# A change to a kernel

A Trainium2 kernel in raw Bass. Each change is traced through the code before it is run; then its result is given, and at the end why.

## The inputs

The reference program's inputs, by name, type and shape:

~~~text
L0_attn_data: float32 [4, 512, 512]
L0_attn_mask: int32 [512, 512]
L0_attn_weight: float32 [512, 512]
L0_attn_bias: float32 [512]
L0_ffn_c1_w: float32 [16, 512]
L0_ffn_c2_w: float32 [1792, 16]
L0_ffn_w1: float32 [1792, 512]
L0_ffn_w2t: float32 [1792, 512]
L1_attn_Wqkv: float32 [512, 384]
L1_attn_bqkv: float32 [384]
L1_attn_Wo: float32 [128, 512]
L1_attn_bo: float32 [512]
L1_ffn_base_w: float32 [512, 512]
L1_ffn_base_b: float32 [512]
L1_ffn_A: float32 [64, 512]
L1_ffn_B: float32 [16, 512, 64]
L1_ffn_router_w: float32 [16, 512]
~~~

## The kernel

This version passes the check below. Parts that the changes do not touch are left out, as marked.

~~~python
from contextlib import ExitStack
import concourse.bass as bass
import numpy as np
from concourse import mybir
P = 128
BANK = 512
ALU = mybir.AluOpType
ACT = mybir.ActivationFunctionType
AX = mybir.AxisListType
F32 = mybir.dt.float32
F32R = mybir.dt.float32r
BF16 = mybir.dt.bfloat16
# ... lines 13 to 32 left out
    out: bass.AP,
    experts: int,
):
# ... lines 36 to 42 stand in the diff
    SEG = 32
    KD = D // P
    TT = S // P
    CH = B
    PIECES = -(-INTER // BANK)
    PW = [min(BANK, INTER - p * BANK) for p in range(PIECES)]
    KE = E * R // P
# ... lines 50 to 55 left out
    x_rows = x_in.rearrange("b (t p) d -> b p t d", p=P)
# ... lines 57 to 64 left out
    with ctx:
        def sem(name):
            return ctx.enter_context(nc.semaphore(name))
# ... lines 68 to 70 left out
            def take(self, name, shape, dt=F32):
                t = nc.alloc_sbuf_tensor_at(name, shape, dt, offset=self.end)
                size = int(np.prod(shape[1:])) * mybir.dt.size(dt)
                self.end += -(-size // 32) * 32
                return t
        def raw_at(name, shape, offset):
            return nc.alloc_sbuf_tensor_at(name, shape, F32, offset=offset)
        def phase(at):
            return -(-at // BANK) * BANK
        few = Span(-(-nc.sbuf_base // 64) * 64)
        ident = few.take("ident", [P, P])
        ident_bf = few.take("ident_bf", [P, P], BF16)
        restart = few.take("restart", [P, BANK], BF16)
        restart_e = few.take("restart_e", [P, TT * E])
# ... lines 85 to 90 stand in the diff
        comb = few.take("comb", [P, TT, E])
        gate_p = few.take("gate_p", [P, TT, E])
        is_top = few.take("is_top", [P, TT, E])
        top_cnt = few.take("top_cnt", [P, TT, E])
        top_w = few.take("top_w", [P, 2, TT, E])
        row_a = few.take("row_a", [P, TT])
        top_p = few.take("top_p", [P, 2, TT])
        s_max = few.take("s_max", [P, TT])
        s_neg = few.take("s_neg", [P, TT])
        p_sum = few.take("p_sum", [P, TT])
        p_inv = few.take("p_inv", [P, TT])
        seg_top = few.take("seg_top", [P, BANK // SEG])
        both = Span(phase(few.end))
        x_tile = both.take("x_tile", [P, TT, D])
# ... lines 105 to 107 left out
        xT_hi = both.take("xT_hi", [P, KD, S], F32R)
        xT_lo = both.take("xT_lo", [P, KD, S], F32R)
# ... lines 110 to 112 left out
        c1_stack = span_c.take("c1_stack", [P, KD, P], F32R)
        c1_nat = span_c.take("c1_nat", [P, KD, RANK])
        span_s = Span(phase(span_c.end))
        ws_hi = span_s.take("ws_hi", [P, KD, D], F32R)
        ws_raw = raw_at("ws_raw", [P, KD, D], span_s.end)
        ws_lo = span_s.take("ws_lo", [P, KD, D], F32R)
# ... lines 119 to 126 left out
        w1_hi_t = span_1h.take("w1_hi_t", [P, IT, KD, P], F32R)
        span_1l = Span(span_1h.end)
        w1_raw = raw_at("w1_raw", [P, IT, KD, P], span_1l.end)
        w1_lo_t = span_1l.take("w1_lo_t", [P, IT, KD, P], F32R)
# ... lines 131 to 136 left out
        base_hi = next_1h.take("base_hi", [P, KD, D], F32R)
        base_raw = raw_at("base_raw", [P, KD, D], next_1l.end)
        base_lo = next_1l.take("base_lo", [P, KD, D], F32R)
# ... lines 140 to 142 left out
        prod_hi = next_1h.take("prod_hi", [P, KE, S], F32R)
        prod = raw_at("prod", [P, KE, S], next_1l.end)
        prod_lo = next_1l.take("prod_lo", [P, KE, S], F32R)
# ... lines 146 to 148 left out
        b_hi = next_2h.take("b_hi", [P, KE, D], F32R)
        b_raw = raw_at("b_raw", [P, KE, D], next_2l.end)
        b_lo = next_2l.take("b_lo", [P, KE, D], F32R)
        pT_hi = next_2h.take("pT_hi", [P, TT, S], F32R)
        pT_lo = next_2l.take("pT_lo", [P, TT, S], F32R)
# ... lines 154 to 170 left out
        probs = rest_t.take("probs", [P, TT, S])
# ... lines 172 to 175 left out
        v_lo = rest_t.take("v_lo", [P, TT, DH], F32R)
        assert max(phase(max(span_t.end, before_h.end)) + D * 4, rest_t.end) <= nc.sbuf_usable_end
        banks = [ctx.enter_context(nc.psum_tensor(f"bank{i}", [P, BANK], F32)) for i in range(8)]
# ... lines 179 to 185 stand in the diff
        ld_moments = sem("ld_moments")
        ld_res = sem("ld_res")
        st_rows = sem("st_rows")
        ld_c1 = sem("ld_c1")
# ... lines 190 to 192 left out
        ld_w1 = [sem(f"ld_w1_{i}") for i in range(IT)]
# ... lines 194 to 200 left out
        c1_zero = sem("c1_zero")
        c1_hi = sem("c1_hi")
        c1_split = sem("c1_split")
        c2_zero = sem("c2_zero")
        c2_hi = sem("c2_hi")
        c2_split = sem("c2_split")
        ws_hi_done = sem("ws_hi_done")
        ws_split = sem("ws_split")
        w1_hi = sem("w1_hi")
        w1_lo = sem("w1_lo")
        w2_hi = sem("w2_hi")
        w2_lo = sem("w2_lo")
        mask_sum = sem("mask_sum")
        mask_cnt = sem("mask_cnt")
        mask_on = sem("mask_on")
# ... lines 216 to 221 stand in the diff
        xn_ready = sem("xn_ready")
        xT_tr = sem("xT_tr")
        xT_hi_done = sem("xT_hi_done")
# ... lines 225 to 238 left out
        up_done = sem("up_done")
# ... lines 240 to 277 left out
        p_hi_done = sem("p_hi_done")
        p_split = sem("p_split")
# ... lines 280 to 286 left out
        y_read = sem("y_read")
        o_done = sem("o_done")
        o_read = sem("o_read")
        end_y_done = sem("end_y_done")
# ... lines 291 to 298 left out
        def transpose_rows(pe, g, tt):
            pe.wait_ge(xn_ready, g * TT + tt + 1)
# ... lines 301 to 304 left out
        def rows_hi(act, g, tt):
            act.wait_ge(xT_tr, (0 if opens(g) else g - CH + 1) * TT + tt + 1)
            nc.scalar.activation(xT_hi[:, :, tt * P:(tt + 1) * P],
                                 rows_bank(g, tt)[:].rearrange("p (k t) -> p k t", k=KD), ACT.Copy).then_inc(xT_hi_done, 1)
        def rows_lo(dve, g, tt):
            dve.wait_ge(xT_hi_done, g * TT + tt + 1)
            cols = slice(tt * P, (tt + 1) * P)
            nc.vector.tensor_tensor(xT_lo[:, :, cols], rows_bank(g, tt)[:].rearrange("p (k t) -> p k t", k=KD),
                                    xT_hi[:, :, cols].bitcast(F32), ALU.subtract).then_inc(xT_done, 1)
        def rows_stats(dve, g, tt):
            if tt == 0:
                dve.wait_ge(ld_x, g * 16 + 16)
            nc.vector.bn_stats(bn[:, tt, :], x_tile[:, tt, :]).then_inc(stats_in, 1)
        def rows_moments():
            for tt in range(TT):
# ... lines 320 to 341 stand in the diff
            act.wait_ge(xn_ready, g * KD + k + 1)
            nc.scalar.activation(xT_hi[:, k, :], x_tile[:, k, :], ACT.Copy).then_inc(xT_hi_done, 1)
        def turned_lo(dve, g, k):
            dve.wait_ge(xT_hi_done, g * KD + k + 1)
            nc.vector.tensor_tensor(xT_lo[:, k, :], x_tile[:, k, :], xT_hi[:, k, :].bitcast(F32), ALU.subtract).then_inc(xT_done, 1)
        def gate(gp, g, tt):
            gp.wait_ge(silu_done, g * TT + tt + 1)
            nc.gpsimd.tensor_tensor(g_tile[:, tt, :], g_tile[:, tt, :], s_tile[:, tt, :], ALU.mult).then_inc(s_free, 1)
            if tt == 0:
                gp.wait_ge(ld_res, g * 16 + 16)
            gp.wait_ge(s_free, g * TT + tt + 1 + TT)
            nc.gpsimd.tensor_tensor(g_tile[:, tt, :], g_tile[:, tt, :], x_res[:, tt, :], ALU.add).then_inc(rows_done, 1)
        def half(i):
            return slice(i * D // 2, (i + 1) * D // 2)
        def rows(tt):
            return slice(tt * P, (tt + 1) * P)
# ... lines 358 to 361 left out
        def three(dst, pairs, start=True, stop=True):
            mms = [(a, b) for ah, al, bh, bl in pairs for a, b in ((ah, bh), (ah, bl), (al, bh))]
            for n, (a, b) in enumerate(mms):
                last = nc.tensor.matmul(dst, a, b, start=(start and n == 0), stop=(stop and n == len(mms) - 1))
            return last
# ... lines 367 to 369 left out
        c2_f = first[:].bitcast(F32).rearrange("p a t n -> p (a t n)")[:, 0:INTER]
        C2_PARTS = [slice(0, BANK), slice(BANK, INTER)]
        up = [banks[0], banks[1]]
        acc = [banks[2 + tt] for tt in range(TT)]
        sel = banks[6]
        mask_bank = banks[5]
# ... lines 376 to 406 stand in the diff
                sp.dma_start(w2_raw[:, it - 2], w2[it - 2]).then_inc(ld_w2[it - 2], 16)
                if it == 4:
                    sp.dma_start(bias_a[:], b_s0.rearrange("(a n) -> a n", a=1).to_broadcast([P, D])).then_inc(ld_bias, 16)
            def turn(c, p, tt):
                sp.wait_ge(sel_count, c * NSEL + p * TT + tt + 1)
                sp.sem_inc(turns, 1)
                sp.dma_start_transpose(first[:, p % 2, 0:PW[p] // P, rows(tt)], counts[:, tt, 0:PW[p]])\
# ... lines 414 to 417 left out
            def next_b(i):
                part = slice(i * KE // 2, (i + 1) * KE // 2)
                sp.wait_ge(down_done, (CH - 1) * IT + part.stop)
                sp.dma_start(b_raw[:, part, :], lora_b[:, part, :]).then_inc(ld_b[i], 16)
            def next_rows(c, source):
                sp.wait_ge(xT_done, c * TT + TT)
                sp.dma_start(x_tile[:], source).then_inc(ld_x, 16)
                sp.dma_start(x_res[:], x_rows[c]).then_inc(ld_res, 16)
            def next_row(c, tt):
                if tt:
                    sp.wait_ge(stats_in, (c + 1) * TT + tt)
                else:
                    sp.wait_ge(xn_ready, c * TT + TT)
                sp.dma_start(row[:], x_rows[c + 1][:, tt, :]).then_inc(ld_row, 16)
            def moments_out(c):
                sp.wait_ge(rstd_step, c * 2 + 4)
                with nc.allow_non_contiguous_dma(reason="one column for each tile"):
                    sp.dma_start(moments_of[0], mean_var[:, :, 0]).then_inc(st_moments, 16)
                    sp.dma_start(moments_of[1], rstd[:]).then_inc(st_moments, 16)
            def moments_in(c):
                sp.wait_ge(st_moments, c * 32 + 32)
                sp.dma_start(bias_b[:], moments[0:1, :].to_broadcast([P, S])).then_inc(ld_moments, 16)
                sp.dma_start(row[:], moments[1:2, :].to_broadcast([P, S])).then_inc(ld_moments, 16)
            def chunk(c, source, last):
# ... lines 442 to 454 left out
                if last:
                    sp.wait_ge(s_biased, CH * TT)
                    sp.dma_start(bias_a[:], bo.rearrange("(a n) -> a n", a=1).to_broadcast([P, D])).then_inc(ld_bo, 16)
                    sp.wait_ge(xn_ready, CH * TT)
# ... lines 459 to 461 left out
                for tt in range(TT):
# ... lines 463 to 465 left out
                    if last and tt == 0:
                        sp.wait_ge(up_done, (CH - 1) * IT + KD + 1)
# ... lines 468 to 505 left out
            def rows_after(c, source):
                sp.wait_ge(xT_done, (c + CH) * TT + TT)
                sp.dma_start(x_tile[:], source).then_inc(ld_x, 16)
# ... lines 509 to 535 left out
            for i in range(2):
                sp.wait_ge(end_done, i + 1)
                sp.dma_start(out_rows[CH - 1][:, TT - 1, half(i)], g_tile[:, TT - 1, half(i)]).then_inc(st_out, 16)
            sp.wait_ge(st_out, CH * TT * 16 + 16)
        @block.gpsimd
        def _(gp):
            gp.memset(ident[:], 0.0).then_inc(consts_gp, 1)
            gp.memset(ident_bf[:], 0.0).then_inc(consts_gp, 1)
            gp.memset(neg_half[:], -0.5).then_inc(consts_gp, 1)
            gp.memset(eps[:], EPS).then_inc(consts_gp, 1)
            gp.wait_ge(consts_gp, 4)
            for m in (ident, ident_bf):
# ... lines 548 to 554 stand in the diff
            def w2_rest(it):
                gp.wait_ge(w2_hi, it + 1)
                nc.gpsimd.tensor_tensor(w2_lo_t[:, it, :], w2_raw[:, it, :], w2_hi_t[:, it, :].bitcast(F32),
                                        ALU.subtract).then_inc(w2_lo, 1)
            w1_rest(0)
            w1_rest(1)
            gp.wait_ge(c2_split, 2)
            for it in range(2, IT + 2):
                if it == 9:
                    rows_rstd(gp, 1)
# ... lines 565 to 567 left out
            gp.wait_ge(ld_bias, 16)
            nc.gpsimd.tensor_scalar(bias_a[:], bias_a[:], 0.5, 1.0, ALU.mult, ALU.mult).then_inc(half_bias, 1)
            gp.wait_ge(half_bias, 1)
            def head(c):
                for tt in range(TT):
                    gp.wait_ge(s0_read, c * TT + tt + 1)
                    nc.gpsimd.tensor_tensor(s_tile[:, tt, :], s_tile[:, tt, :], bias_a[:], ALU.add).then_inc(s_biased, 1)
            def next_layer():
                gp.wait_ge(wqkv_hi_done, 2)
                for k in range(KD):
                    nc.gpsimd.tensor_tensor(wqkv_lo[:, k, :], wqkv_raw[:, k, :], wqkv_hi[:, k, :].bitcast(F32),
                                            ALU.subtract).then_inc(wqkv_split, 1)
                nc.gpsimd.tensor_tensor(a_lo[:], a_raw[:], a_hi[:].bitcast(F32),
                                        ALU.subtract).then_inc(wqkv_split, 1)
                gp.wait_ge(ld_bo, 16)
                nc.gpsimd.tensor_scalar(bias_a[:], bias_a[:], 0.5, 1.0, ALU.mult, ALU.mult).then_inc(bo_half, 1)
                for k in range(KD):
                    gp.wait_ge(base_hi_done, k + 1)
                    nc.gpsimd.tensor_tensor(base_lo[:, k, :], base_raw[:, k, :], base_hi[:, k, :].bitcast(F32),
                                            ALU.subtract).then_inc(base_split, 1)
                gp.wait_ge(base_hi_done, KD + 1)
                nc.gpsimd.tensor_tensor(wo_lo[:], wo_raw[:], wo_hi[:].bitcast(F32),
                                        ALU.subtract).then_inc(base_split, 1)
            def next_b(ks):
                for k in ks:
                    gp.wait_ge(b_hi_done, k + 1)
# ... lines 594 to 629 left out
        def _(act):
# ... lines 631 to 662 left out
            def next_b(i):
                act.wait_ge(ld_b[i // 2], 16)
                for k in range(2 * i, 2 * i + 2):
                    nc.scalar.activation(b_hi[:, k, :], b_raw[:, k, :], ACT.Copy).then_inc(b_hi_done, 1)
            def body(c, first, last):
                for it in range(IT):
                    act.wait_ge(up_done, c * IT + it + 1)
                    if it:
                        act.wait_ge(h_split, c * IT + it)
                    nc.scalar.activation(h[:], up[it % 2][:], ACT.Relu).then_inc(relu_done, 1)
                    if first:
                        if it == 0:
                            for k in range(KD):
                                act.wait_ge(ws0_masked, k + 1)
                                nc.scalar.activation(ws_hi[:, k, :], ws_raw[:, k, :], ACT.Copy).then_inc(ws_hi_done, 1)
# ... lines 678 to 692 left out
                    nc.scalar.activation(h_hi[:, it % 2, :], h[:], ACT.Copy).then_inc(h_hi_done, 1)
                for tt in range(TT):
                    if last:
                        rows_hi(act, CH, tt)
                    else:
                        turned_hi(act, c + 1, tt)
                    if last and tt % 2:
                        next_b(2 + tt // 2)
                act.wait_ge(down_done, c * IT + IT)
# ... lines 702 to 714 stand in the diff
            t_round(0)
            w1_round(1)
            nc.scalar.activation(c2_stack[:, C2_PARTS[1]], c2_f[:, C2_PARTS[1]], ACT.Copy).then_inc(c2_hi, 1)
# ... lines 718 to 723 left out
            def probs_exp(c, tt):
                act.wait_ge(neg_max, c * TT + tt + 1)
                act.wait_ge(silu_done, (c + CH - 1) * TT + tt + 1)
                nc.scalar.activation(probs[:, tt, :], sc[tt % 2][:], ACT.Exp, bias=s_neg[:, tt:tt + 1], scale=QK_SCALE,
                                     accum_out=p_sum[:, tt:tt + 1]).then_inc(exp_done, 1)
            def prods_hi(c, kt):
                act.wait_ge(prod_done, c * KE + kt + 1)
# ... lines 731 to 737 stand in the diff
            def chunk(c, is_first, last):
                act.wait_ge(proj_done, c * 4 + 1)
                nc.scalar.activation(logits, pj[0][R:R + E, :], ACT.Copy).then_inc(logits_out, 1)
                for j in range(EPT):
                    last_read = nc.scalar.activation(res[j * R:(j + 1) * R, :], pj[0][0:R, :], ACT.Copy)
# ... lines 743 to 747 left out
                for j, src in enumerate((pj[1], sc[0], sc[1])):
                    if j == 2:
                        act.wait_ge(comb_tr, c + 1)
                        nc.scalar.activation(combT[0:E, :], tr[0][0:E, :], ACT.Copy).then_inc(comb_out, 1)
                    act.wait_ge(proj_done, c * 4 + j + 2)
                    nc.scalar.activation(qkv[:, j, :], src[:], ACT.Identity, bias=bqkv_col[:, j:j + 1]).then_inc(proj_read, 1)
                    if j < 2:
                        act.wait_ge(proj_read, c * 4 + j + 2)
                        nc.scalar.activation(qk_hi[:, j, :], qkv[:, j, :], ACT.Copy).then_inc(qk_hi_done, 1)
# ... lines 757 to 772 stand in the diff
                for tt in range(3):
                    gate_tanh(c, tt)
                if not last:
                    for tt in range(TT):
                        rows_hi(act, c + CH + 1, tt)
                    gate_tanh(c, 3)
                else:
                    for i in range(2):
                        act.wait_ge(end_g, i + 1)
                        nc.scalar.activation(probs[:, TT - 1, half(i)], g_tile[:, TT - 1, half(i)], ACT.Tanh,
                                             scale=0.5).then_inc(end_tanh, 1)
            chunk(0, True, False)
            with act.Fori(1, CH - 1) as c:
                chunk(c, False, False)
            chunk(CH - 1, False, True)
# ... lines 788 to 817 stand in the diff
            dve.wait_ge(consts_dve, 7)
            with nc.allow_low_precision(reason="counts of ones"):
                nc.vector.reduce_sum(row_cnt[:, 0:KD * MB].rearrange("p (k n) -> p k n", k=KD),
                                     mask_nat[:].rearrange("p k (n s) -> p k n s", s=SEG), AX.X).then_inc(mask_sum, 1)
            def c2_rest(i):
                dve.wait_ge(c2_hi, i + 1)
                part = c2_stack[2 * Q:3 * Q, C2_PARTS[i]]
                nc.vector.tensor_tensor(part, c2_f[2 * Q:3 * Q, C2_PARTS[i]], part.bitcast(F32),
                                        ALU.subtract).then_inc(c2_split, 1)
            def t_rest(c):
                dve.wait_ge(t_hi, c + 1)
                nc.vector.tensor_tensor(t_stack[Q:2 * Q, :], sel[Q:2 * Q, :], t_stack[Q:2 * Q, :].bitcast(F32),
                                        ALU.subtract).then_inc(t_split, 1)
# ... lines 831 to 843 left out
            def select_count(c, p, tt):
# ... lines 845 to 851 left out
                nc.vector.tensor_tensor_scan(kept[:, tt, 0:PW[p]], restart[:, 0:PW[p]], eq[:, 0:PW[p]], 0.0,
                                             ALU.mult, ALU.add).then_inc(sel_count, 1)
# ... lines 854 to 857 left out
            def body(c, last):
                for it in range(IT):
# ... lines 860 to 870 left out
                    nc.vector.scalar_tensor_tensor(h[:], which, 1.0, h[:], ALU.is_equal, ALU.mult).then_inc(h_masked, 1)
                    if last and IT - 8 <= it < IT - 4:
                        rows_stats(dve, c + 1, it - (IT - 8))
                    if last and it == IT - 4:
                        dve.wait_ge(stats_in, (c + 1) * TT + TT)
                    if not last and it in (1, 2, 3, 4):
# ... lines 877 to 882 stand in the diff
                    nc.vector.tensor_tensor(h_lo[:, it % 2, :], h[:], h_hi[:, it % 2, :].bitcast(F32),
                                            ALU.subtract).then_inc(h_split, 1)
                    if it == 0:
                        select_count(c, 1, 0)
                    if it == (IT - 4 if last else 5):
# ... lines 888 to 897 stand in the diff
                    else:
                        turned_lo(dve, c + 1, tt)
                for tt in range(TT):
                    dve.wait_ge(tanh_done, c * TT + tt + 1)
                    nc.vector.scalar_tensor_tensor(g_tile[:, tt, :], g_tile[:, tt, :], 1.0, acc[tt][:],
                                                   ALU.add, ALU.mult).then_inc(silu_done, 1)
            c2_rest(0)
            t_rest(0)
            dve.wait_ge(mask_cnt, 1)
# ... lines 907 to 920 stand in the diff
            for tt in range(1, TT):
                select(0, 0, tt)
# ... lines 923 to 931 left out
            def route(c):
# ... lines 933 to 961 left out
                step(v.tensor_tensor(top_w[:, 0], top_w[:, 0], top_w[:, 1], ALU.add))
                step(v.scalar_tensor_tensor(comb[:], top_w[:, 0], SCALING, wide(row_a), ALU.mult, ALU.mult))
                assert steps[0] == NROUTE
            def score_peak(c, tt):
# ... lines 966 to 968 left out
                nc.vector.tensor_scalar(s_neg[:, tt:tt + 1], s_max[:, tt:tt + 1], -QK_SCALE, None, ALU.mult).then_inc(neg_max, 1)
            def prods(c, kt):
                dve.wait_ge(ld_spread[kt // KG], c * EPT * 16 + EPT * 16)
# ... lines 972 to 978 stand in the diff
                if tt == 0:
                    dve.wait_ge(g_free, c + CH + 1)
                nc.vector.tensor_tensor(g_tile[:, tt, :], y[tt][:], bias_b[:], ALU.add).then_inc(y_read, 1)
            def s_out(c, tt):
# ... lines 983 to 986 left out
                nc.vector.scalar_tensor_tensor(s_tile[:, tt, :], sc[(tt + 1) % 2][:], p_inv[:, tt:tt + 1], bias_a[:],
                                               ALU.mult, ALU.add).then_inc(o_read, 1)
            def silu(c, tt):
                dve.wait_ge(tanh_done, (c + CH) * TT + tt + 1)
                nc.vector.scalar_tensor_tensor(g_tile[:, tt, :], probs[:, tt, :], 1.0, g_tile[:, tt, :],
                                               ALU.add, ALU.mult).then_inc(silu_done, 1)
            def end_tile(c):
# ... lines 994 to 997 left out
                for i in range(2):
                    g, s, t = g_tile[:, tt, half(i)], s_tile[:, tt, half(i)], probs[:, tt, half(i)]
                    dve.wait_ge(end_y_done, i + 1)
                    nc.vector.tensor_tensor(g, y_end[i][:, half(i)], bias_b[:, half(i)], ALU.add).then_inc(end_g, 1)
                    dve.wait_ge(end_g, i + 1)
                    nc.vector.tensor_tensor(s, s, g, ALU.mult).then_inc(end_gs, 1)
                    dve.wait_ge(end_gs, i + 1)
                    dve.wait_ge(end_tanh, i + 1)
                    nc.vector.scalar_tensor_tensor(g, t, 1.0, s, ALU.add, ALU.mult).then_inc(end_silu, 1)
                    dve.wait_ge(end_silu, i + 1)
                    nc.vector.tensor_tensor(g, g, x_res[:, tt, half(i)], ALU.add).then_inc(end_done, 1)
            def chunk(c, is_first, last):
# ... lines 1010 to 1012 left out
                for j in range(2):
                    dve.wait_ge(qk_hi_done, c * 2 + j + 1)
                    nc.vector.tensor_tensor(qk_lo[:, j, :], qkv[:, j, :], qk_hi[:, j, :].bitcast(F32),
                                            ALU.subtract).then_inc(qk_split, 1)
# ... lines 1017 to 1024 left out
                nc.vector.tensor_tensor(v_lo[:], tr[1][:].rearrange("p (t d) -> p t d", t=TT), v_hi[:].bitcast(F32),
                                        ALU.subtract).then_inc(v_split, 1)
                if not last:
                    dve.wait_ge(stats_in, (c + CH + 1) * TT + TT)
                score_peak(c, 1)
# ... lines 1030 to 1043 stand in the diff
                prods(c, 6)
                prods(c, 7)
                dve.wait_ge(exp_done, c * TT + TT)
                nc.vector.reciprocal(p_inv[:], p_sum[:]).then_inc(inv_step, 1)
                dve.wait_ge(inv_step, c * 2 + 1)
                nc.vector.tensor_scalar(p_inv[:], p_inv[:], 0.5, None, ALU.mult).then_inc(inv_step, 1)
                dve.wait_ge(a_hi_done, c + 1)
                nc.vector.tensor_tensor(at_lo[:], sc[0][:], at_hi[:].bitcast(F32), ALU.subtract).then_inc(a_split, 1)
# ... lines 1052 to 1070 left out
        def _(pe):
# ... lines 1072 to 1095 left out
            def up_product(c, it, early=False):
                if it >= 2:
                    pe.wait_ge(relu_done, c * IT + it - 1)
                elif not early:
                    pe.wait_ge(s0_read, c * TT + TT - 1 + it)
                pe.wait_ge(w1_lo, it + 1)
                three(up[it % 2][:], [(w1_hi_t[:, it, k, :], w1_lo_t[:, it, k, :], xT_hi[:, k, :], xT_lo[:, k, :])
                                      for k in range(KD)]).then_inc(up_done, 1)
# ... lines 1104 to 1153 left out
            def keep_going(n):
                for _ in range(n):
                    nc.tensor.matmul(banks[7][:], restart[:, 0:P], restart[:], start=True, stop=True)
            pe.wait_ge(restart_in, 2)
            keep_going(WARM[0])
            pe.wait_ge(consts_gp, 6)
            for tt in range(TT):
# ... lines 1161 to 1174 stand in the diff
            for tt in range(TT):
                s_product(0, tt, True)
                if tt < TT - 1:
# ... lines 1178 to 1190 left out
            def base(c, tt, k0=0, k1=KD):
                if k0 == 0:
                    pe.wait_ge(y_read, c * TT + tt + 1)
                    if tt < 2:
                        pe.wait_ge(proj_read, c * 4 + tt + 1)
                three(y[tt][:], [(xT_hi[:, k, rows(tt)], xT_lo[:, k, rows(tt)], base_hi[:, k, :], base_lo[:, k, :])
                                     for k in range(k0, k1)], start=(k0 == 0), stop=False)
            def lora(c, tt, k0, k1):
                for k in range(k0, k1):
                    if tt == 0:
                        pe.wait_ge(prod_split, c * KE + k + 1)
                    last = three(y[tt][:], [(prod_hi[:, k, rows(tt)], prod_lo[:, k, rows(tt)], b_hi[:, k, :], b_lo[:, k, :])],
# ... lines 1203 to 1226 stand in the diff
                    pe.wait_ge(o_read, c * TT + TT + tt - 1)
                three(sc[(tt + 1) % 2][:], [(at_hi[:, rows(tt)], at_lo[:, rows(tt)], wo_hi[:], wo_lo[:])]).then_inc(o_done, 1)
            def chunk(c, is_first, last_chunk):
# ... lines 1230 to 1233 left out
                three(pj[0][0:R + E, :], [(a_hi[:, k, :], a_lo[:, k, :], xT_hi[:, k, :], xT_lo[:, k, :])
                                          for k in range(KD)]).then_inc(proj_done, 1)
                for j, dst in enumerate((pj[1], sc[0], sc[1])):
                    if is_first and j == 1:
                        pe.wait_ge(silu_done, CH * TT)
                    if j == 1:
                        pe.wait_ge(o_read, c * TT + TT)
# ... lines 1241 to 1249 stand in the diff
                        routed.then_inc(route_in, 1)
                        three(dst[:], parts[2:], start=False).then_inc(proj_done, 1)
                    elif j == 1:
                        three(dst[:], parts).then_inc(proj_done, 1)
                    else:
                        three(dst[:], parts[0:2], stop=False)
                        pe.wait_ge(route_step, c * NROUTE + NROUTE)
                        three(dst[:], parts[2:3], start=False, stop=False)
                        for tt in range(TT):
                            combined = nc.tensor.transpose(tr[0][0:E, rows(tt)], comb[:, tt, :], ident[:])
                        combined.then_inc(comb_tr, 1)
                        three(dst[:], parts[3:], start=False).then_inc(proj_done, 1)
# ... lines 1262 to 1265 left out
                base(c, 0, 0, 1)
                pe.wait_ge(proj_read, c * 4 + 4)
                for tt in range(TT):
                    last = nc.tensor.transpose(tr[1][:, rows(tt)], qkv[:, 2, rows(tt)], ident[:])
                last.then_inc(v_tr, 1)
                scores(c, 1)
                base(c, 0, 1, KD)
                scores(c, 2)
                base(c, 1, 0, 2)
# ... lines 1275 to 1294 stand in the diff
                lora(c, 1, 0, KE)
                project(c, 1)
                lora(c, 2, 0, KE)
                project(c, 2)
                if last_chunk:
# ... lines 1300 to 1302 left out
                else:
                    pe.wait_ge(y_read, c * TT + TT + 2)
# ... lines 1305 to 1316 left out
def kernel(**inputs):
    import concourse.bacc as bacc
    from concourse.bass_utils import run_bass_kernel_spmd
    x, w1, w2 = (np.asarray(inputs[n]) for n in ("L0_attn_data", "L0_ffn_w1", "L0_ffn_w2t"))
    D = x.shape[-1]
# ... lines 1322 to 1327 stand in the diff
    laid = {
        "x": x,
        "x_turned": x.transpose(0, 2, 1).reshape(x.shape[0], KD, P, -1).transpose(0, 2, 1, 3),
        "mask": by_k(np.asarray(inputs["L0_attn_mask"])),
# ... lines 1332 to 1338 stand in the diff
        "bqkv": np.asarray(inputs["L1_attn_bqkv"]),
        "wo": np.asarray(inputs["L1_attn_Wo"]),
        "bo": np.asarray(inputs["L1_attn_bo"]),
        "base_w": by_k(np.asarray(inputs["L1_ffn_base_w"])),
        "base_b": np.asarray(inputs["L1_ffn_base_b"]),
# ... lines 1344 to 1352 left out
    shape = arrays["in_x"].shape
# ... lines 1354 to 1357 left out
~~~

## The check

Each version is built for the chip and then run in the instruction-level simulator with its race detector on. The run must end, and the outputs must be finite and agree with the reference within bounds. A version can fail by a data race, a semaphore race, a deadlock, NaN or inf, wrong values, a read of memory that it has not written, or a refusal by the build. The simulator fills memory that was never written with NaN and refuses most reads of bytes that still belong to an earlier tile.

## Change 1, to the kernel above

~~~diff
--- before.py
+++ after.py
@@ -36,7 +36,7 @@
     B, S, D = x_in.shape
     IT = w1.shape[0]
     INTER = IT * P
-    RANK = c2_w.shape[0]
+    RANK = c1_w.shape[2]
     DH = wo.shape[0]
     E = experts
     R = a_w.shape[2] - E
@@ -85,6 +85,7 @@
         neg_half = few.take("neg_half", [P, TT])
         eps = few.take("eps", [P, TT])
         bn = few.take("bn", [P, TT, 6])
+        shift = few.take("shift", [P, TT])
         mean_var = few.take("mean_var", [P, TT, 2])
         rstd = few.take("rstd", [P, TT])
         bqkv_col = few.take("bqkv_col", [P, 3])
@@ -179,7 +180,7 @@
         consts_gp = sem("consts_gp")
         consts_dve = sem("consts_dve")
         restart_in = sem("restart_in")
-        ld_x_first = sem("ld_x_first")
+        ld_x_first = [sem(f"ld_x_first_{tt}") for tt in range(TT - 1)]
         ld_x = sem("ld_x")
         ld_row = sem("ld_row")
         st_moments = sem("st_moments")
@@ -216,6 +217,9 @@
         ws0_masked = sem("ws0_masked")
         half_bias = sem("half_bias")
         stats_in = sem("stats_in")
+        stats_first = sem("stats_first")
+        neg_mean = sem("neg_mean")
+        rstd_first = sem("rstd_first")
         stats = sem("stats")
         rstd_step = sem("rstd_step")
         shifted = sem("shifted")
@@ -320,22 +324,23 @@
                 last = nc.vector.bn_aggr(mean_var[:, tt, :], bn[:, tt, :])
             last.then_inc(stats, 1)
         def rows_rstd(gp, g):
-            gp.wait_ge(stats, g + 1)
+            gp.wait_ge(stats, g)
             nc.gpsimd.tensor_tensor(rstd[:], mean_var[:, :, 1], eps[:], ALU.add).then_inc(rstd_step, 1)
-            gp.wait_ge(rstd_step, g * 2 + 1)
+            gp.wait_ge(rstd_step, g * 2 - 1)
             nc.gpsimd.tensor_tensor(rstd[:], rstd[:], neg_half[:], ALU.pow).then_inc(rstd_step, 1)
         def rows_norm(dve, g, tts=range(TT)):
-            dve.wait_ge(rstd_step, g * 2 + 2)
+            dve.wait_ge(rstd_step, g * 2)
             for tt in tts:
                 nc.vector.tensor_scalar(x_tile[:, tt, :], x_tile[:, tt, :], mean_var[:, tt, 0:1],
                                         rstd[:, tt:tt + 1], ALU.subtract, ALU.mult).then_inc(xn_ready, 1)
         def turned_stats(dve, g, tt):
             dve.wait_ge(ld_row, ((g - 1) * TT + tt + 1) * 16)
             nc.vector.bn_stats(bn[:, tt, :], row[:]).then_inc(stats_in, 1)
-        def turned_norm(dve, g, k):
+        def turned_shift(dve, g, k):
             dve.wait_ge(ld_moments, g * 2 * 16)
             dve.wait_ge(ld_x, g * 16 + 16)
             nc.vector.tensor_tensor(x_tile[:, k, :], x_tile[:, k, :], bias_b[:], ALU.subtract).then_inc(shifted, 1)
+        def turned_scale(dve, g, k):
             dve.wait_ge(shifted, (g - 1) * KD + k + 1)
             nc.vector.tensor_tensor(x_tile[:, k, :], x_tile[:, k, :], row[:], ALU.mult).then_inc(xn_ready, 1)
         def turned_hi(act, g, k):
@@ -376,31 +381,29 @@
         first_bank = banks[7][:].bitcast(BF16)[:, 0:S]
         first_counts = [counts, first[:, 1]]
         NSEL = PIECES * TT
-        WARM = (28, 4)
+        WARM = (12, 2, 4)
         MB = D // SEG
         logits = qkv[R:R + E, 2, :]
         pj = [banks[0], banks[1]]
         y = [banks[tt] for tt in range(TT)]
-        y_end = [banks[3], banks[1]]
+        y_end = [banks[3], banks[6]]
         KG = KE // 4
         sc = [banks[4], banks[5]]
         tr = [banks[6], banks[7]]
+        pt = [banks[6], banks[7], banks[4], banks[5]]
         NROUTE = 18
         block = ctx.enter_context(nc.Block())
         @block.sync
         def _(sp):
-            for q in range(2):
-                sp.dma_start(x_tile[:, 2 * q:2 * q + 2, :], x_rows[0][:, 2 * q:2 * q + 2, :])\
-                    .then_inc(ld_x if q else ld_x_first, 16)
-                if q == 0:
-                    sp.dma_start(c1_nat[:], c1_w).then_inc(ld_c1, 16)
+            for tt in range(TT):
+                sp.dma_start(x_tile[:, tt, :], x_rows[0][:, tt, :]).then_inc(ld_x if tt == TT - 1 else ld_x_first[tt], 16)
+            for it in range(2):
+                sp.dma_start(w1_raw[:, it], w1[it]).then_inc(ld_w1[it], 16)
             sp.dma_start(mask_nat[:], mask).then_inc(ld_mask, 16)
-            sp.wait_ge(c2_zero, 1)
+            sp.wait_ge(c2_zero, 4)
             for q in range(4):
                 sp.dma_start(c2_f[q * Q:q * Q + RANK, :], c2_w).then_inc(ld_c2, 16)
-            sp.dma_start(w1_raw[:, 0], w1[0]).then_inc(ld_w1[0], 16)
             sp.dma_start(ws_raw[:], w_s0).then_inc(ld_ws0, 16)
-            sp.dma_start(w1_raw[:, 1], w1[1]).then_inc(ld_w1[1], 16)
             for it in range(2, IT + 2):
                 if it < IT:
                     sp.dma_start(w1_raw[:, it], w1[it]).then_inc(ld_w1[it], 16)
@@ -548,7 +551,14 @@
                 gp.affine_select(out=m[:], in_=m[:], compare_op=ALU.not_equal, fill=1.0, base=0,
                                  pattern=[[-1, P]], channel_multiplier=1).then_inc(consts_gp, 1)
             gp.sem_inc(s_free, TT)
-            rows_rstd(gp, 0)
+            for tt in range(TT):
+                one = slice(tt, tt + 1)
+                gp.wait_ge(neg_mean, tt + 1)
+                nc.gpsimd.tensor_tensor(rstd[:, one], mean_var[:, tt, 1:2], eps[:, one], ALU.add).then_inc(rstd_first, 1)
+                gp.wait_ge(rstd_first, 3 * tt + 1)
+                nc.gpsimd.tensor_tensor(rstd[:, one], rstd[:, one], neg_half[:, one], ALU.pow).then_inc(rstd_first, 1)
+                gp.wait_ge(rstd_first, 3 * tt + 2)
+                nc.gpsimd.tensor_tensor(shift[:, one], shift[:, one], rstd[:, one], ALU.mult).then_inc(rstd_first, 1)
             def w1_rest(it):
                 gp.wait_ge(w1_hi, it + 1)
                 nc.gpsimd.tensor_tensor(w1_lo_t[:, it], w1_raw[:, it], w1_hi_t[:, it].bitcast(F32), ALU.subtract).then_inc(w1_lo, 1)
@@ -702,13 +712,31 @@
                 act.wait_ge(g_free, c + 1)
                 for tt in range(TT):
                     nc.scalar.activation(g_tile[:, tt, :], acc[tt][:], ACT.Tanh, scale=0.5).then_inc(tanh_done, 1)
+            def first_norm(tt):
+                act.wait_ge(rstd_first, 3 * tt + 3)
+                nc.scalar.activation(x_tile[:, tt, :], x_tile[:, tt, :], ACT.Identity, bias=shift[:, tt:tt + 1],
+                                     scale=rstd[:, tt:tt + 1]).then_inc(xn_ready, 1)
+            nc.scalar.dma_start(c1_nat[:], c1_w).then_inc(ld_c1, 16)
+            act.wait_ge(consts_gp, 4)
+            nc.scalar.activation(s_neg[:], eps[:], ACT.Identity)
+            act.wait_ge(restart_in, 2)
+            quarter = INTER // 4
+            for q in range(4):
+                nc.scalar.activation(c2_f[:, q * quarter:(q + 1) * quarter], restart[:, 0:quarter], ACT.Copy,
+                                     scale=0.0).then_inc(c2_zero, 1)
             act.wait_ge(ld_c1, 16)
             act.wait_ge(c1_zero, 1)
             for q in range(4):
                 last_hi = nc.scalar.activation(c1_stack[:, :, q * Q:q * Q + RANK], c1_nat[:], ACT.Copy)
             last_hi.then_inc(c1_hi, 1)
-            for tt in range(TT):
-                rows_hi(act, 0, tt)
+            first_norm(0)
+            first_norm(1)
+            rows_hi(act, 0, 0)
+            first_norm(2)
+            rows_hi(act, 0, 1)
+            first_norm(3)
+            rows_hi(act, 0, 2)
+            rows_hi(act, 0, 3)
             w1_round(0)
             act.wait_ge(ld_c2, 4 * 16)
             nc.scalar.activation(c2_stack[:, C2_PARTS[0]], c2_f[:, C2_PARTS[0]], ACT.Copy).then_inc(c2_hi, 1)
@@ -731,7 +759,7 @@
                 nc.scalar.activation(prod_hi[:, kt, :], prod[:, kt, :], ACT.Copy).then_inc(prod_hi_done, 1)
             def probs_hi(c, kt):
                 act.wait_ge(p_tr, c * TT + kt + 1)
-                nc.scalar.activation(pT_hi[:, kt, :], tr[kt % 2][:], ACT.Copy).then_inc(p_hi_done, 1)
+                nc.scalar.activation(pT_hi[:, kt, :], pt[kt][:], ACT.Copy).then_inc(p_hi_done, 1)
             def gate_tanh(c, tt):
                 act.wait_ge(y_read, (c + 1) * TT + tt + 1)
                 nc.scalar.activation(probs[:, tt, :], g_tile[:, tt, :], ACT.Tanh, scale=0.5).then_inc(tanh_done, 1)
@@ -757,16 +785,19 @@
                 probs_exp(c, 0)
                 act.wait_ge(v_tr, c + 1)
                 nc.scalar.activation(v_hi[:], tr[1][:].rearrange("p (t d) -> p t d", t=TT), ACT.Copy).then_inc(v_hi_done, 1)
-                for tt in range(1, TT):
-                    probs_exp(c, tt)
-                for kt in range(3):
+                probs_exp(c, 1)
+                probs_exp(c, 2)
+                prods_hi(c, 0)
+                prods_hi(c, 1)
+                probs_exp(c, 3)
+                for kt in range(2, 4):
                     prods_hi(c, kt)
                 probs_hi(c, 0)
                 probs_hi(c, 1)
-                prods_hi(c, 3)
+                prods_hi(c, 4)
                 probs_hi(c, 2)
                 probs_hi(c, 3)
-                for kt in range(4, KE):
+                for kt in range(5, KE):
                     prods_hi(c, kt)
                 act.wait_ge(pv_done, c + 1)
                 nc.scalar.activation(at_hi[:], sc[0][:], ACT.Copy).then_inc(a_hi_done, 1)
@@ -788,30 +819,28 @@
         @block.vector
         def _(dve):
             nc.vector.memset(restart[:], 2.0).then_inc(restart_in, 1)
-            nc.vector.memset(restart_e[:], 2.0).then_inc(consts_dve, 1)
+            nc.vector.memset(c1_stack[:].bitcast(F32), 0.0).then_inc(c1_zero, 1)
             dve.wait_ge(restart_in, 1)
             nc.vector.memset(restart[:].rearrange("p (s n) -> p s n", n=SEG)[:, :, 0:1], 0.0).then_inc(restart_in, 1)
-            nc.vector.memset(c2_f, 0.0).then_inc(c2_zero, 1)
-            nc.vector.memset(c1_stack[:].bitcast(F32), 0.0).then_inc(c1_zero, 1)
+            nc.vector.memset(restart_e[:], 2.0).then_inc(consts_dve, 1)
             nc.vector.memset(seg_ones, 0.0).then_inc(consts_dve, 1)
-            dve.wait_ge(consts_dve, 2)
+            nc.vector.memset(comb[:], 0.0).then_inc(consts_dve, 1)
+            dve.wait_ge(consts_dve, 3)
             nc.vector.memset(restart_e[:].rearrange("p (s n) -> p s n", n=E)[:, :, 0:1], 0.0).then_inc(consts_dve, 1)
             for q in range(4):
                 nc.vector.memset(g_tile[q * Q:(q + 1) * Q, 0, q * Q:(q + 1) * Q], 1.0).then_inc(consts_dve, 1)
             dve.sem_inc(y_read, TT)
             dve.sem_inc(o_read, TT)
+            for tt in range(TT):
+                dve.wait_ge(ld_x if tt == TT - 1 else ld_x_first[tt], 16)
+                nc.vector.bn_stats(bn[:, tt, :], x_tile[:, tt, :]).then_inc(stats_in, 1)
+                dve.wait_ge(stats_in, tt + 1)
+                nc.vector.bn_aggr(mean_var[:, tt, :], bn[:, tt, :]).then_inc(stats_first, 1)
+                dve.wait_ge(stats_first, tt + 1)
+                nc.vector.tensor_scalar(shift[:, tt:tt + 1], mean_var[:, tt, 0:1], -1.0, None, ALU.mult).then_inc(neg_mean, 1)
             dve.wait_ge(c1_hi, 1)
             lo_rows = c1_stack[:, :, 3 * Q:3 * Q + RANK]
             nc.vector.tensor_tensor(lo_rows, c1_nat[:], lo_rows.bitcast(F32), ALU.subtract).then_inc(c1_split, 1)
-            dve.wait_ge(ld_x_first, 16)
-            for tt in range(2):
-                nc.vector.bn_stats(bn[:, tt, :], x_tile[:, tt, :]).then_inc(stats_in, 1)
-            dve.wait_ge(ld_x, 16)
-            for tt in range(2, TT):
-                nc.vector.bn_stats(bn[:, tt, :], x_tile[:, tt, :]).then_inc(stats_in, 1)
-            dve.wait_ge(stats_in, TT)
-            rows_moments()
-            rows_norm(dve, 0)
             for tt in range(TT):
                 rows_lo(dve, 0, tt)
             dve.wait_ge(ld_mask, 16)
@@ -877,6 +906,8 @@
                         turned_stats(dve, c + 1, it - 1)
                     if not last and it == 5:
                         dve.wait_ge(stats_in, (c + 1) * TT + TT)
+                    if not last and IT - 5 <= it < IT - 1:
+                        turned_shift(dve, c + 1, it - (IT - 5))
                     if it == 0:
                         select_largest(c, 1, 0)
                     dve.wait_ge(h_hi_done, c * IT + it + 1)
@@ -888,10 +919,8 @@
                         rows_moments()
                     if last and it == IT - 2:
                         rows_norm(dve, c + 1)
-                    if not last and IT - 4 <= it < IT - 1:
-                        turned_norm(dve, c + 1, it - (IT - 4))
-                    if not last and it == IT - 2:
-                        turned_norm(dve, c + 1, KD - 1)
+                    if not last and IT - 5 <= it < IT - 1:
+                        turned_scale(dve, c + 1, it - (IT - 5))
                 for tt in range(TT):
                     if last:
                         rows_lo(dve, c + 1, tt)
@@ -907,14 +936,17 @@
             nc.vector.tensor_scalar(on[:, 0:KD * MB], mask_bank[:, 0:KD * MB], 0.0, None, ALU.is_gt).then_inc(mask_on, 1)
             dve.wait_ge(mask_on, 1)
             dve.wait_ge(ld_ws0, 16)
+            def ws_rest(k):
+                dve.wait_ge(ws_hi_done, k + 1)
+                nc.vector.tensor_tensor(ws_lo[:, k, :], ws_raw[:, k, :], ws_hi[:, k, :].bitcast(F32),
+                                        ALU.subtract).then_inc(ws_split, 1)
             for k in range(KD):
                 part = ws_raw[:, k, :].rearrange("p (n s) -> p n s", s=SEG)
                 nc.vector.tensor_tensor(part, part, on[:, k * MB:(k + 1) * MB][:, :, None].to_broadcast([P, MB, SEG]),
                                         ALU.mult).then_inc(ws0_masked, 1)
-            for k in range(KD):
-                dve.wait_ge(ws_hi_done, k + 1)
-                nc.vector.tensor_tensor(ws_lo[:, k, :], ws_raw[:, k, :], ws_hi[:, k, :].bitcast(F32),
-                                        ALU.subtract).then_inc(ws_split, 1)
+                if k:
+                    ws_rest(k - 1)
+            ws_rest(KD - 1)
             select_largest(0, 0, 0)
             c2_rest(1)
             select_count(0, 0, 0)
@@ -972,7 +1004,7 @@
                 nc.vector.tensor_tensor(prod[:, kt, :], prod[:, kt, :], res[:], ALU.mult).then_inc(prod_done, 1)
             def probs_lo(c, kt):
                 dve.wait_ge(p_hi_done, c * TT + kt + 1)
-                nc.vector.tensor_tensor(pT_lo[:, kt, :], tr[kt % 2][:], pT_hi[:, kt, :].bitcast(F32),
+                nc.vector.tensor_tensor(pT_lo[:, kt, :], pt[kt][:], pT_hi[:, kt, :].bitcast(F32),
                                         ALU.subtract).then_inc(p_split, 1)
             def y_out(c, tt):
                 dve.wait_ge(y_done, c * TT + tt + 1)
@@ -1030,14 +1062,15 @@
                 if not last:
                     rows_moments()
                 score_peak(c, 2)
+                prods(c, 0)
+                prods(c, 1)
                 score_peak(c, 3)
                 if not last:
                     rows_norm(dve, c + CH + 1)
-                for kt in range(4):
+                for kt in range(2, 5):
                     prods(c, kt)
                 probs_lo(c, 0)
                 probs_lo(c, 1)
-                prods(c, 4)
                 prods(c, 5)
                 probs_lo(c, 2)
                 probs_lo(c, 3)
@@ -1161,14 +1194,17 @@
                 if tt == TT - 1:
                     pe.wait_ge(xT_done, 1)
                 transpose_rows(pe, 0, tt)
-            keep_going(WARM[1])
+                keep_going(WARM[1 if tt < TT - 1 else 2])
             pe.wait_ge(c1_split, 1)
             pe.wait_ge(xT_done, TT)
             rank_product()
+            pe.wait_ge(w1_lo, 1)
+            parts = [(w1_hi_t[:, 0, k, :], w1_lo_t[:, 0, k, :], xT_hi[:, k, :], xT_lo[:, k, :]) for k in range(KD)]
+            three(up[0][:], parts[0:2], stop=False)
             pe.wait_ge(mask_sum, 1)
             nc.tensor.matmul(mask_bank[:, 0:KD * MB], seg_ones, row_cnt[:, 0:KD * MB],
                              start=True, stop=True).then_inc(mask_cnt, 1)
-            up_product(0, 0, True)
+            three(up[0][:], parts[2:], start=False).then_inc(up_done, 1)
             pe.wait_ge(c2_split, 1)
             select(0, 0, 0)
             up_product(0, 1, True)
@@ -1203,24 +1239,27 @@
                                  start=False, stop=(k == KE - 1))
                 if k1 == KE:
                     last.then_inc(y_done, 1)
+            def end_base(c, i):
+                tt, cols = TT - 1, half(i)
+                if i == 0:
+                    pe.wait_ge(y_read, c * TT + TT)
+                else:
+                    pe.wait_ge(p_split, c * TT + TT)
+                three(y_end[i][:, cols], [(xT_hi[:, k, rows(tt)], xT_lo[:, k, rows(tt)], base_hi[:, k, cols], base_lo[:, k, cols])
+                                          for k in range(KD)], stop=False)
             def end_half(c, i):
                 tt, cols = TT - 1, half(i)
-                pe.wait_ge(y_read, c * TT + TT + 2 * i)
                 three(y_end[i][:, cols],
-                      [(xT_hi[:, k, rows(tt)], xT_lo[:, k, rows(tt)], base_hi[:, k, cols], base_lo[:, k, cols])
-                       for k in range(KD)]
-                      + [(prod_hi[:, k, rows(tt)], prod_lo[:, k, rows(tt)], b_hi[:, k, cols], b_lo[:, k, cols])
-                         for k in range(KE)]).then_inc(end_y_done, 1)
+                      [(prod_hi[:, k, rows(tt)], prod_lo[:, k, rows(tt)], b_hi[:, k, cols], b_lo[:, k, cols])
+                       for k in range(KE)], start=False).then_inc(end_y_done, 1)
             def probs_transpose(c, kt):
                 if kt == 0:
                     pe.wait_ge(comb_out, c + 1)
                     pe.wait_ge(exp_done, c * TT + TT)
                 elif kt == 1:
                     pe.wait_ge(v_split, c + 1)
-                else:
-                    pe.wait_ge(p_split, c * TT + kt - 1)
-                for tt in range(TT):
-                    last = nc.tensor.transpose(tr[kt % 2][:, rows(tt)], probs[:, tt, rows(kt)], ident[:])
+                for tt in range(TT):
+                    last = nc.tensor.transpose(pt[kt][:, rows(tt)], probs[:, tt, rows(kt)], ident[:])
                 last.then_inc(p_tr, 1)
             def project(c, tt):
                 if tt >= 2:
@@ -1241,9 +1280,8 @@
                     d = slice(j * DH, (j + 1) * DH)
                     parts = [(wqkv_hi[:, k, d], wqkv_lo[:, k, d], xT_hi[:, k, :], xT_lo[:, k, :]) for k in range(KD)]
                     if j == 0:
-                        three(dst[:], parts[0:1], stop=False)
+                        three(dst[:], parts[0:2], stop=False)
                         pe.wait_ge(logits_out, c + 1)
-                        three(dst[:], parts[1:2], start=False, stop=False)
                         for tt in range(TT):
                             routed = nc.tensor.transpose(tr[0][:, tt * E:(tt + 1) * E], logits[:, rows(tt)],
                                                          ident[R:R + E, R:R + E])
@@ -1275,20 +1313,20 @@
                 scores(c, 3)
                 base(c, 1, 2, KD)
                 base(c, 2)
-                probs_transpose(c, 0)
-                probs_transpose(c, 1)
-                if not last_chunk:
-                    base(c, 3, 0, 2)
-                probs_transpose(c, 2)
-                probs_transpose(c, 3)
-                if not last_chunk:
-                    base(c, 3, 2, KD)
+                for kt in range(TT):
+                    probs_transpose(c, kt)
+                if last_chunk:
+                    end_base(c, 0)
+                else:
+                    base(c, 3)
                 if is_first:
                     pe.wait_ge(b_split, KE)
                 lora(c, 0, 0, 4)
                 pe.wait_ge(p_split, c * TT + TT)
                 three(sc[0][:], [(v_hi[:, k, :], v_lo[:, k, :], pT_hi[:, k, :], pT_lo[:, k, :])
                                  for k in range(TT)]).then_inc(pv_done, 1)
+                if last_chunk:
+                    end_base(c, 1)
                 lora(c, 0, 4, KE)
                 pe.wait_ge(a_split, c + 1)
                 project(c, 0)
@@ -1322,6 +1360,7 @@
     KD, IT = D // P, w1.shape[0] // P
     def by_k(w):
         return w.T.reshape(KD, P, -1).transpose(1, 0, 2)
+    c2 = np.asarray(inputs["L0_ffn_c2_w"])
     lora_b = np.asarray(inputs["L1_ffn_B"])
     E, _, R = lora_b.shape
     a_w = np.concatenate([np.asarray(inputs["L1_ffn_A"]), np.asarray(inputs["L1_ffn_router_w"])])
@@ -1332,7 +1371,7 @@
         "w_s0": by_k(np.asarray(inputs["L0_attn_weight"])),
         "b_s0": np.asarray(inputs["L0_attn_bias"]),
         "c1_w": by_k(np.asarray(inputs["L0_ffn_c1_w"])),
-        "c2_w": np.asarray(inputs["L0_ffn_c2_w"]).T,
+        "c2_w": c2.T,
         "w1": w1.reshape(IT, P, KD, P).transpose(0, 3, 2, 1),
         "w2": w2.reshape(IT, P, D),
         "wqkv": np.asarray(inputs["L1_attn_Wqkv"]).reshape(KD, P, -1).transpose(1, 0, 2),
~~~

### Trace

1. The hunks in order.
 - `RANK = c1_w.shape[2]`: the shape source of the rank.
 - `shift` [P, TT] is added to `few`.
 - `ld_x_first` becomes a list of TT-1 semaphores; `stats_first`, `neg_mean`, `rstd_first` are new.
 - `rows_rstd` and `rows_norm` lower their thresholds on `stats` and `rstd_step`; `turned_norm` splits into `turned_shift` and `turned_scale`.
 - `WARM`, `y_end[1]` (bank 6 for bank 1) and the new `pt` list (banks 6, 7, 4, 5).
 - SP: four x loads, w1 loads moved forward, `c2_zero` waited to 4, the c1 load removed.
 - Pool: `rows_rstd(gp, 0)` is replaced by three small operations per tile on `rstd`, `shift`, `rstd_first`.
 - ACT: c1 load, c2 zeroing, `first_norm`, interleaved `rows_hi`; `probs_hi` reads `pt`; `probs_exp` and `prods_hi` reordered.
 - DVE: memset order, a `comb` memset, per-tile statistics, no first `rows_moments` or `rows_norm`; shift and scale moved in `body`; `ws_rest` interleaved; `probs_lo` reads `pt`; `prods` reordered.
 - PE: warm-up after each transpose, the first up product split, `end_base`, transposes without the `p_split` wait, the routing order.
 - Host: `c2` named.

2. Start-up loads. Are all four x tiles waited for on their own semaphores? SP signals `ld_x_first[0..2]` and then `ld_x` for tile 3. DVE waits `ld_x if tt == TT - 1 else ld_x_first[tt]` at 16. `ld_x` still stands at 16 after the first rows, so `turned_shift` for g=1 waits 1*16+16 = 32, one later load. This closes.

3. c2 zeroing. ACT waits `restart_in` 2, so both writes of `restart` precede its read; the values are 2.0 and 0.0, and `scale=0.0` gives 0. Four quarters increment `c2_zero` to 4, and SP waits 4 before loading `c2_f`. The `s_neg[:]` activation reads `eps` after `consts_gp` 4, which needs all four memsets because the two `affine_select` calls come after Pool's own wait for 4. This closes.

4. First normalization, tile 0: DVE `bn_stats`, `stats_in` 1, `bn_aggr`, `stats_first` 1, `shift` = -mean, `neg_mean` 1. Pool then adds (`rstd_first` 1), raises to the power (2), multiplies `shift` (3). ACT waits 3*0+3 = 3. At tile 3 Pool waits 10 and 11 and ACT waits 12, the total. No DVE wait on ACT stands before the statistics loop ends, as `c1_hi` is waited for afterwards. ACT writes `x_tile` and increments `xn_ready` to 1..4, which `transpose_rows` waits for. Is there a cycle through `c1_zero`? DVE issues that memset second, without a wait. This closes.

5. `consts_dve`. New increments: `restart_e`, `seg_ones`, `comb` = 3, the strided memset = 4, four blocks = 8. The unchanged line is `dve.wait_ge(consts_dve, 7)`, one short of 8. Can the last block of the ones be unwritten when PE reads `seg_ones`? PE waits `mask_sum`, incremented by a DVE `reduce_sum` issued after that block; the Trainium skill's PSUM page calls the VectorE queue strict FIFO. Between the two, DVE also waits on `stats_in` 1 to 4, raised by instructions behind the block. The short count leaves no visible unordered read.

6. Warm-up matmuls into `banks[7]` now fall between transposes. `rows_bank` is left out. Before the change `keep_going` already wrote bank 7 straight after the four transposes, with only `xT_done` 1 waited for, so tiles 1 to 3 could not have had their rows in bank 7 without a conflict. Tile 3's wait for `xT_done` 1 suggests that it shares tile 0's bank. Nothing printed opens a fault here.

7. Later-row statistics: `stats` was incremented first for g=0. That `rows_moments()` is removed, so after g=1 `stats` is 1, and `rows_rstd(gp, 1)` waits `stats` ≥ g = 1. It raises `rstd_step` to 1, waits 2*1-1 = 1, and raises it to 2. `rows_norm` waits g*2, consistent for row-major g = CH. Who else waits on `rstd_step`?

8. SP does: `moments_out(c)` has `sp.wait_ge(rstd_step, c * 2 + 4)`, and no hunk touches it. Before, g=0 gave 2 and g=1 gave 4, so c=0 waited exactly for g = c+1 = 1. Now the total after g = c+1 is 2c+2. For c=0 SP needs 4 and has 2; for c=1 it needs 6 and has 4.
 Could the omitted call site pass a smaller c? The passing version had to read `mean_var` and `rstd` of g=1 after the fourth increment, so the first effective threshold was at least 4; `moments_in(c)` with `c * 32 + 32` also fits c=0 first.

9. Can g=2 supply increments 3 and 4 while SP stands there? `rows_rstd(gp, 2)` waits `stats` ≥ 2, raised by DVE in `body(1)`. DVE is still in `body(0)`: at it = IT-5 it enters `turned_shift(dve, 1, 0)`, which begins `dve.wait_ge(ld_moments, g * 2 * 16)` = 32. `ld_moments` comes only from `moments_in(0)`, which waits `st_moments` 32, and those two stores are issued in `moments_out(0)` behind its wait. The cycle is SP on `rstd_step`, Pool on `stats`, DVE on `ld_moments`, SP. No other printed line increments `rstd_step`; the first tiles now increment `rstd_first`. The cycle closes on every schedule.

10. Does `body(0)` take this path? `last` is false while c < CH-1, and the layer-two calls `chunk(0…)`, `Fori(1, CH - 1)`, `chunk(CH - 1…)` imply more than one chunk. So g=1 is turned and needs the moments.

11. Remaining places, briefly. `turned_shift` runs for it = IT-5..IT-2 with k = 0..3 and `turned_scale` follows with `shifted` at (g-1)*KD+k+1: consistent. The `ws_rest` interleave waits `ws_hi_done` k for a k already masked: no cycle. The first up product waits `w1_lo` 1, which Pool reaches after its twelve small operations and `w1_round(0)`. The `pt` banks 4 and 5 hold scores that `probs_exp` has read by `exp_done` TT, which the transposes wait for. `end_base` waits `p_split` c*TT+TT before writing bank 6. All of these but the start-up ones lie behind the stop.

12. Weighing: the start-up accesses close, the riskiest being the ones block in step 5. The certain fault is the stale threshold in `moments_out`. The forecast is a deadlock in the first layer's first chunk: SP waits for `rstd_step` 4 with the count at 2, and DVE waits for `ld_moments` 32.

Verdict before the run: it deadlocks (chance of passing: 3 in 100).

### Result

The version deadlocked.

~~~text
DeadlockException: Deadlock detected!
simulate(): machine quiescent with 10 timeline(s) still parked — deadlock:
  Core 0: ACT waits for DVE, DVE waits for SP, SP waits for PL, PL waits for ACT.
  The program has branches, so an instruction said to be still to come may never run.
  Core 0: ACT is stuck at I-1158 (Activation, kernel.py:682): h_split (Sem199) is 9 and must be >= 10. DVE I-2008 (TensorTensor, kernel.py:914) would add 1, but comes 2 instructions after I-2005, where DVE is stuck; 32 more instructions would add to it.
  Core 0: DVE is stuck at I-2005 (EventSemaphore, just before kernel.py:342): ld_moments (Sem109) is 0 and must be >= 32. SP I-194 (DMACopy, kernel.py:442) would add 16, but comes 2 instructions after I-191, where SP is stuck; 3 more instructions would add to it.
  Core 0: SP is stuck at I-191 (DMACopy, kernel.py:438): rstd_step (Sem173) is 2 and must be >= 4. PL I-744 (TensorTensor, kernel.py:328) would add 1, but comes 25 instructions after I-696, where PL is stuck; 5 more instructions would add to it.
  Core 0: PL is stuck at I-696 (TensorTensor, kernel.py:567): w2_hi (Sem161) is 12 and must be >= 13. ACT I-1160 (Activation, kernel.py:657) would add 1,
~~~

## Trying a fix

Steps 8 and 9 found it. SP's `rstd_step` is 2 where `moments_out(0)` needs 4; DVE's `ld_moments` is 0 of 32; PL's `w2_hi` 12 of 13 awaits ACT, whose `h_split` is 9 of 10. The message is cut. `consts_dve` 7 is also stale: step 5 counts 8.

~~~diff
--- before.py
+++ after.py
@@ -434,5 +434,5 @@
                 sp.dma_start(row[:], x_rows[c + 1][:, tt, :]).then_inc(ld_row, 16)
             def moments_out(c):
-                sp.wait_ge(rstd_step, c * 2 + 4)
+                sp.wait_ge(rstd_step, c * 2 + 2)
                 with nc.allow_non_contiguous_dma(reason="one column for each tile"):
                     sp.dma_start(moments_of[0], mean_var[:, :, 0]).then_inc(st_moments, 16)
@@ -845,5 +845,5 @@
                 rows_lo(dve, 0, tt)
             dve.wait_ge(ld_mask, 16)
-            dve.wait_ge(consts_dve, 7)
+            dve.wait_ge(consts_dve, 8)
             with nc.allow_low_precision(reason="counts of ones"):
                 nc.vector.reduce_sum(row_cnt[:, 0:KD * MB].rearrange("p (k n) -> p k n", k=KD),
~~~

Group g = c + 1 ends `rstd_step` at 2c + 2, so SP stores finished moments and DVE gets its 32. Eight increments of `consts_dve` precede the raised wait, so it can be met. The risk is what the stop hid: left-out waits on `rstd_step` or `stats`, and the moved banks in the second layer, `pt` and `y_end`. The printed counts there agree, which favours a pass. Chance of passing: 77 in 100.

The patched version passed the check.

The pass confirms that `c * 2 + 2` cures the deadlock, and that no second fault showed behind it in the simulator; the patched version was not run on a chip. It gives up no part of the change, and SP's stores still wait for Pool's last `rstd_step` increment for their group. The wait for `consts_dve` 8 again covers all its increments, but no run tested that hunk alone, so the pass does not prove that it was needed.

## Why change 1 failed

The rule is the code's own semaphore arithmetic: a wait for at least a count needs that many increments that do not themselves depend on the wait. Before the change, the first rows supplied two of the increments that `moments_out` counts, which made its old threshold right. A chip would hang as well: the Trainium skill's page on debugging hangs names unsatisfiable semaphore waits as a cause.

The trace in hindsight. Steps 8 and 9 decided it. Step 9's cycle through Pool "on `stats`" is not the edge reported: Pool stopped earlier, on `w2_hi`, waiting for ACT, which waits for DVE. Either way Pool cannot reach the third `rstd_step` increment while DVE stands, so the conclusion stands. Steps 6, 8 and 10 leaned on left-out lines (`rows_bank`, the call sites); the deadlock bears out the last two, and the patched version's pass shows no fault from step 6's warm-up matmuls. Step 5 saw the short `consts_dve` count and judged it harmless; the failing run stopped elsewhere, and the patched version mends it together with the fault.

To carry over. When a change moves the first round of increments to another semaphore and rebases the waits, recount every wait on the old semaphore on every engine, including those in functions that the diff does not touch.
